# A change to a kernel

A Trainium2 kernel in Tile for eight cores. Each change is traced through the code before it is run; then its result is given, and at the end why.

## The inputs

From the reference program:

~~~python
kernel_name = 'mk_seq_preln_d2_jaxref_r8_4d83df'
~~~

The reference program's inputs, by name, type and shape, before any split over the cores:

~~~text
L0_attn_x: bfloat16 [4, 1024, 128]
L0_attn_W: bfloat16 [128, 256]
L0_ffn_Wr: bfloat16 [128, 8]
L0_ffn_br: bfloat16 [8]
L0_ffn_ln_g: bfloat16 [128]
L0_ffn_ln_b: bfloat16 [128]
L0_ffn_W1: bfloat16 [8, 128, 512]
L0_ffn_b1: bfloat16 [8, 512]
L0_ffn_W2: bfloat16 [8, 512, 128]
L0_ffn_b2: bfloat16 [8, 128]
L1_attn_wq: bfloat16 [128, 128]
L1_attn_wk: bfloat16 [128, 128]
L1_attn_wv: bfloat16 [128, 128]
L1_attn_wo: bfloat16 [128, 128]
L1_ffn_router_w: bfloat16 [128, 16]
L1_ffn_router_b: bfloat16 [16]
L1_ffn_w1: bfloat16 [16, 128, 256]
L1_ffn_b1: bfloat16 [16, 256]
L1_ffn_w2: bfloat16 [16, 256, 128]
L1_ffn_b2: bfloat16 [16, 128]
~~~

## The kernel

This version passes the check below.

~~~python
from contextlib import ExitStack
import concourse.bass as bass
import concourse.tile as tile
from concourse import mybir
from concourse.libnrt import (
    TRN2_NUM_CORES_PER_NODE,
    PhysicalAddress,
    get_dma_mask_from_physical,
    logical_to_physical_core_id,
)
from concourse.masks import make_identity
F32 = mybir.dt.float32
BF = mybir.dt.bfloat16
FP = mybir.dt.float16
ACT = mybir.ActivationFunctionType
ALU = mybir.AluOpType
AX = mybir.AxisListType
NODE = TRN2_NUM_CORES_PER_NODE
EPS = 1e-5
SCALE = float(8.0 ** 0.5)
def input_shard_spec():
    return {"L0_attn_x": (("core_a", "core_b"), None, None)}
def _arm_core(arm, rank):
    base = arm.logical - arm.logical % 8
    return logical_to_physical_core_id(base + rank, arm.node_id_4, trn_type="TRN2")
def _masks(src, dsts, widths):
    taken, out = 0, []
    for d, w in zip(dsts, widths):
        free = get_dma_mask_from_physical(src, d) & ~taken
        eng = [e for e in range(16) if free >> e & 1][:w]
        assert len(eng) == w, (src, d, w, hex(free))
        m = sum(1 << e for e in eng)
        taken |= m
        out.append(m)
    return out
def _transfer(phys, mask, sem, src, dst):
    pa = PhysicalAddress.from_phys(phys)
    return bass.RemoteDMATransfer(
        dma_engine_mask=mask,
        srcs=[src],
        dsts=[bass.Dst(dst, rid=pa.rid, pnc=pa.pnc, write_sem=sem)],
    )
def kernel(tc, ins, outs):
    nc = tc.nc
    V, S, T, G = nc.vector, nc.scalar, nc.tensor, nc.gpsimd
    groups = [list(range(8))]
    def after(a, b, why):
        tc.add_manual_dep(a.ins, b.ins.name, mybir.DependencyInfo(mybir.DependencyClass.NoSync, mybir.DependencyReason.DATA),
                          reason=why)
    with (
        tc.sbuf_pool(name="cst", bufs=1) as cst,
        tc.sbuf_pool(name="wk", bufs=1) as wk,
        tc.sbuf_pool(name="rot", bufs=2) as rot,
        tc.psum_pool(name="ps", bufs=2) as ps,
        tc.tile_pool(name="dr", bufs=1, space=bass.MemoryType.DRAM) as dr,
        ExitStack() as stack,
    ):
        zs = ExitStack()
        pz = zs.enter_context(tc.psum_pool(name="pz0", bufs=4))
        KP = [wk.tile([128, 2, 128], FP, name="KP%d" % i) for i in range(2)]
        LP = [wk.tile([128, 256], FP, name="LP%d" % i) for i in range(2)]
        KN = wk.tile([128, 4, 128], FP, name="KN")
        KT = wk.tile([128, 512], FP, name="KT")
        XD = dr.tile([2, 512, 128], F32, name="XD")
        GA = wk.tile([128, 8, 512], BF, name="GA")
        V.memset(GA[:].bitcast(F32), 0.0)
        x = ins["L0_attn_x"][0]
        half = nc.sync.partition_id() % 2
        xf = wk.tile([128, 4, 128], BF, name="xf")
        xo = wk.tile([128, 4, 128], BF, name="xo")
        nc.scalar.dma_start(out=xf[:], in_=x[0:512, :].rearrange("(t p) d -> p t d", p=128))
        nc.sync.dma_start(out=xo[:], in_=x[bass.ds(half * 512, 512), :].rearrange("(t p) d -> p t d", p=128))
        lng = cst.tile([128, 2], BF, name="lng")
        nc.scalar.dma_start(out=lng[:, 0:1], in_=ins["L0_ffn_ln_g"][:, None])
        nc.scalar.dma_start(out=lng[:, 1:2], in_=ins["L0_ffn_ln_b"][:, None])
        w0 = cst.tile([128, 256], BF, name="w0")
        nc.scalar.dma_start(out=w0[:], in_=ins["L0_attn_W"][:, :])
        b1r = cst.tile([8, 512], BF, name="b1r")
        nc.scalar.dma_start(out=b1r[:], in_=ins["L0_ffn_b1"][:, :])
        S.preload_act_table(ACT.Sigmoid)
        ident = cst.tile([128, 128], BF, name="ident")
        identf = cst.tile([128, 128], F32, name="identf")
        make_identity(nc, ident[:])
        make_identity(nc, identf[:])
        identh = cst.tile([128, 128], FP, name="identh")
        V.tensor_copy(identh[:], ident[:])
        nhalf = cst.tile([128, 8], F32, name="nhalf")
        G.memset(nhalf[:], -0.5)
        low = cst.tile([128, 128], BF, name="low")
        G.affine_select(out=low[:], in_=ident[:], pattern=[[0, 128]], compare_op=ALU.not_equal, fill=-1.0, base=-127,
                        channel_multiplier=1)
        sel = cst.tile([8, 8, 128], BF, name="sel")
        V.memset(sel[:], 0.0)
        V.tensor_copy(sel[:, :, 127], ident[0:8, 0:8])
        wr = cst.tile([128, 8], BF, name="wr")
        nc.scalar.dma_start(out=wr[:], in_=ins["L0_ffn_Wr"][:, :])
        br = cst.tile([128, 8], BF, name="br")
        nc.scalar.dma_start(out=br[:], in_=ins["L0_ffn_br"][None, :].to_broadcast([128, 8]))
        b2 = cst.tile([8, 128], BF, name="b2")
        nc.scalar.dma_start(out=b2[:], in_=ins["L0_ffn_b2"][:, :])
        W1 = cst.tile([128, 8, 512], BF, name="W1")
        W2 = cst.tile([128, 8, 4, 128], BF, name="W2")
        for q in range(4):
            e = slice(2 * q, 2 * q + 2)
            nc.sync.dma_start(out=W1[:, e, :], in_=ins["L0_ffn_W1"][e].rearrange("e d f -> d e f"))
        for q in range(4):
            e = slice(2 * q, 2 * q + 2)
            nc.sync.dma_start(out=W2[:, e], in_=ins["L0_ffn_W2"][e].rearrange("e (p c) d -> p e c d", c=4))
        aw = cst.tile([128, 4, 128], BF, name="aw")
        for i, n in enumerate(("wq", "wk", "wv", "wo")):
            nc.sync.dma_start(out=aw[:, i, :], in_=ins["L1_attn_" + n][:, :])
        rw = cst.tile([128, 16], BF, name="rw")
        nc.sync.dma_start(out=rw[:], in_=ins["L1_ffn_router_w"][:, :])
        rb = cst.tile([128, 16], BF, name="rb")
        nc.sync.dma_start(out=rb[:], in_=ins["L1_ffn_router_b"][None, :].to_broadcast([128, 16]))
        c2 = cst.tile([16, 128], BF, name="c2")
        nc.sync.dma_start(out=c2[:], in_=ins["L1_ffn_b2"][:, :])
        X1 = cst.tile([128, 16, 256], BF, name="X1")
        X1h = cst.tile([128, 16, 256], FP, name="X1h")
        X2 = cst.tile([128, 16, 2, 128], BF, name="X2")
        for q in range(4):
            e = slice(4 * q, 4 * q + 4)
            nc.sync.dma_start(out=X1[:, e, :], in_=ins["L1_ffn_w1"][e].rearrange("e d f -> d e f"))
            nc.sync.dma_start(out=X2[:, e], in_=ins["L1_ffn_w2"][e].rearrange("e (p c) d -> p e c d", c=2))
        cc = stack.enter_context(
            tc.collective(replica_groups=groups, shared_outs=[KP[0][:], LP[0][:], KP[1][:], LP[1][:], XD[:], GA[:]], sems=5))
        lngf = cst.tile([128, 1], F32, name="lngf")
        S.copy(lngf[:], lng[:, 0:1])
        Am = cst.tile([128, 128], BF, name="Am")
        S.activation(Am[:, 0:127], low[:, 0:127], ACT.Copy, scale=lngf[:])
        S.copy(Am[:, 127:128], lng[:, 1:2])
        wrc = cst.tile([128, 8], F32, name="wrc")
        X0h = cst.tile([128, 8, 512], FP, name="X0h")
        def fold0(e):
            pw = ps.tile([128, 512], F32, name="y%d" % (e % 2), bufs=1)
            T.matmul(pw[:], lhsT=Am[:], rhs=W1[:, e, :], start=True, stop=False)
            T.matmul(pw[:], lhsT=sel[:, e, :], rhs=b1r[:], start=False, stop=True)
            S.copy(X0h[:, e, :], pw[:])
        def warm(n, lhsT, rhs):
            d = pz.tile([128, 512], F32, name="z")
            return [T.matmul(d[:], lhsT=lhsT, rhs=rhs, start=True, stop=True, skip_group_check=True) for _ in range(n)]
        def stats(src, n):
            st = rot.tile([128, n, 6], F32, name="st%d" % n)
            mv = rot.tile([128, n, 2], F32, name="mv%d" % n, bufs=4)
            for t in range(n):
                V.bn_stats(out=st[:, t, :], in_=src[:, t, :])
            for t in range(n):
                V.bn_aggr(out=mv[:, t, :], in_=st[:, t, :])
            return mv
        pows = []
        def rstd_pool(mv, n):
            t = rot.tile([128, n], F32, name="ve%d" % n)
            r = rot.tile([128, n], F32, name="rp%d" % n, bufs=4)
            V.tensor_scalar(out=t[:], in0=mv[:, :, 1], scalar1=EPS, scalar2=None, op0=ALU.add)
            pows.append(G.tensor_tensor(out=r[:], in0=t[:], in1=nhalf[:, 0:n], op=ALU.pow))
            return r
        def norm(out, src, mv, r, n):
            for t in range(n):
                V.tensor_scalar(out=out[:, t, :], in0=src[:, t, :], scalar1=mv[:, t, 0:1], scalar2=r[:, t:t + 1],
                                op0=ALU.subtract, op1=ALU.mult)
        sig = []
        def gru(src, mid=None):
            mv = stats(src, 4)
            r = rstd_pool(mv, 4)
            xn = rot.tile([128, 4, 128], FP, name="xn")
            norm(xn, src, mv, r, 4)
            pt = ps.tile([128, 512], FP, name="t")
            for t in range(4):
                T.transpose(pt[:, 128 * t:128 * t + 128], xn[:, t, :], identh[:])
            if mid:
                mid()
            xT = rot.tile([128, 512], FP, name="xT")
            V.tensor_copy(xT[:], pt[:])
            hg = [pz.tile([128, 512], F32, name="z") for _ in range(2)]
            for c in range(2):
                T.matmul(hg[c][:], lhsT=w0[:, 128 * c:128 * c + 128], rhs=xT[:], start=True, stop=True)
            sg = rot.tile([128, 2, 512], FP, name="sg")
            for c in range(2):
                S.activation(sg[:, c, :], hg[c][:], ACT.Sigmoid)
            a = rot.tile([128, 512], F32, name="a")
            sig.append(S.activation(a[:], hg[1][:], ACT.Sigmoid, scale=-1.0))
            g = rot.tile([128, 512], FP, name="g1")
            V.scalar_tensor_tensor(out=g[:], in0=hg[0][:], scalar=0.5, in1=sg[:, 0, :], op0=ALU.add, op1=ALU.max)
            b = rot.tile([128, 512], FP, name="b")
            V.tensor_tensor(out=b[:], in0=g[:], in1=sg[:, 1, :], op=ALU.mult)
            return a, b
        PE = tc.manual_schedule(engines={mybir.EngineType.PE})
        PE.__enter__()
        warm(11, ident[:], ident[:, None, :].to_broadcast([128, 4, 128]))
        for e in range(3):
            fold0(e)
        def mid():
            for e in range(3, 5):
                fold0(e)
            warm(2, ident[:], W1[:, 0, :])
        af, bf = gru(xf, mid)
        ao, bo = gru(xo)
        for e in range(5, 7):
            fold0(e)
        cen = cst.tile([128, 128], F32, name="cen")
        G.tensor_scalar(out=cen[:], in0=identf[:], scalar1=1.0 / 128, scalar2=None, op0=ALU.subtract)
        two = cst.tile([128, 2], F32, name="two")
        G.memset(two[:, 0:1], 0.0)
        G.memset(two[:, 1:2], 1.0)
        epsb = cst.tile([128, 2], F32, name="epsb")
        G.memset(epsb[:, 0:1], EPS)
        G.memset(epsb[:, 1:2], EPS * EPS)
        wrf = cst.tile([128, 8], F32, name="wrf")
        G.tensor_copy(wrf[:], wr[:])
        rwf = cst.tile([128, 16], F32, name="rwf")
        G.tensor_copy(rwf[:], rw[:])
        hv = nc.gpsimd.partition_id() % 2
        flag = cst.tile([128, 1], F32, name="flag")
        flagi = G.tensor_copy(flag[:], two[:, bass.ds(hv, 1)])
        for i in pows:
            after(flagi, i, "order")
        pc = ps.tile([128, 8], F32, name="t")
        T.matmul(pc[:], lhsT=cen[:], rhs=wrf[:], start=True, stop=True)
        S.copy(wrc[:], pc[:])
        px = ps.tile([128, 512], BF, name="t")
        for t in range(4):
            T.transpose(px[:, 128 * t:128 * t + 128], xo[:, t, :], ident[:])
        xoT = wk.tile([128, 512], BF, name="xoT")
        S.copy(xoT[:], px[:])
        pc = ps.tile([128, 16], F32, name="t")
        T.matmul(pc[:], lhsT=cen[:], rhs=rwf[:], start=True, stop=True)
        rwc = cst.tile([128, 16], F32, name="rwc")
        S.copy(rwc[:], pc[:])
        fold0(7)
        PE.__exit__(None, None, None)
        hf = wk.tile([128, 512], F32, name="hf")
        V.tensor_tensor_scan(out=hf[:], data0=af[:], data1=bf[:], initial=0.0, op0=ALU.mult, op1=ALU.add)
        cr = wk.tile([128, 1], F32, name="cr")
        V.tensor_tensor(out=cr[:], in0=hf[:, 511:512], in1=flag[:], op=ALU.mult)
        lnexp = S.preload_act_table_set("natural_log_exp_and_others")
        for i in sig:
            after(lnexp, i, "table")
        def ln_act(out, in_, func, **kw):
            i = S.activation(out, in_, func, **kw)
            after(i, lnexp, "table")
            return i
        x1 = wk.tile([128, 4, 128], F32, name="x1")
        x2 = wk.tile([128, 4, 128], F32, name="x2")
        ho = wk.tile([128, 512], F32, name="ho")
        xs = wk.tile([128, 512], F32, name="xs")
        xg = wk.tile([128, 512], FP, name="xg")
        G.memset(xg[:], 1.0)
        xm = [wk.tile([128, 8, 256], FP, name="xm%d" % g) for g in range(2)]
        oT = [wk.tile([8, 256], FP, name="oT%d" % g) for g in range(2)]
        gt = [wk.tile([128, 2], F32, name="gt%d" % g) for g in range(2)]
        xsi = {}
        def pre_ffn0(g):
            c = slice(256 * g, 256 * g + 256)
            tt = slice(2 * g, 2 * g + 2)
            V.tensor_tensor_scan(out=ho[:, c], data0=ao[:, c], data1=bo[:, c],
                                 initial=cr[:] if g == 0 else ho[:, 255:256], op0=ALU.mult, op1=ALU.add)
            ph = ps.tile([128, 2, 128], F32, name="t")
            for t in range(2):
                T.transpose(ph[:, t, :], ho[:, 256 * g + 128 * t:256 * g + 128 * t + 128], identf[:])
            xsi[g] = G.tensor_tensor(out=xs[:, c], in0=ho[:, c], in1=xoT[:, c], op=ALU.add)
            V.tensor_tensor(out=x1[:, tt], in0=ph[:], in1=xo[:, tt], op=ALU.add)
            pr = ps.tile([128, 2, 8], F32, name="t")
            for t in range(2):
                T.matmul(pr[:, t, :], lhsT=xs[:, 256 * g + 128 * t:256 * g + 128 * t + 128], rhs=wrc[:], start=True, stop=True)
            mv = stats(x1[:, tt], 2)
            l0 = rot.tile([128, 2], F32, name="l0")
            ln_act(l0[:], mv[:, :, 1], ACT.Ln, bias=epsb[:, 0:1])
            l1 = rot.tile([128, 2], F32, name="l1")
            ln_act(l1[:], mv[:, :, 1], ACT.Ln, scale=1.0 + EPS, bias=epsb[:, 1:2])
            q = rot.tile([128, 2], F32, name="q")
            ln_act(q[:], l0[:], ACT.Exp, scale=-0.5)
            rr = rot.tile([128, 2], F32, name="rr")
            ln_act(rr[:], l1[:], ACT.Exp, scale=-0.5)
            lg = rot.tile([128, 2, 8], F32, name="lg")
            for t in range(2):
                V.scalar_tensor_tensor(out=lg[:, t, :], in0=pr[:, t, :], scalar=q[:, t:t + 1], in1=br[:],
                                       op0=ALU.mult, op1=ALU.add)
            mx = rot.tile([128, 2], F32, name="mx")
            V.tensor_reduce(out=mx[:], in_=lg[:], axis=AX.X, op=ALU.max)
            oh = rot.tile([128, 2, 8], FP, name="oh")
            V.tensor_tensor(out=oh[:], in0=lg[:], in1=mx[:, :, None].to_broadcast([128, 2, 8]), op=ALU.is_equal)
            xn2 = rot.tile([128, 2, 128], FP, name="xn2")
            norm(xn2, x1[:, tt], mv, rr, 2)
            pt = ps.tile([128, 256], FP, name="t")
            for t in range(2):
                T.transpose(pt[:, 128 * t:128 * t + 128], xn2[:, t, :], identh[:])
            ln_act(xg[0:127, c], pt[0:127, :], ACT.Copy)
            for i in range(2):
                pm = ps.tile([128, 4, 256], FP, name="t")
                for k in range(4):
                    for t in range(2):
                        T.transpose(pm[:, k, 128 * t:128 * t + 128],
                                    oh[:, t, 4 * i + k:4 * i + k + 1].to_broadcast([128, 128]), identh[:])
                V.tensor_tensor(out=xm[g][:, 4 * i:4 * i + 4, :], in0=xg[:, None, c].to_broadcast([128, 4, 256]), in1=pm[:],
                                op=ALU.mult)
            po = ps.tile([8, 256], FP, name="t")
            for t in range(2):
                T.transpose(po[:, 128 * t:128 * t + 128], oh[:, t, :], identh[:])
            ln_act(oT[g][:], po[:], ACT.Copy)
            V.tensor_tensor(out=lg[:], in0=lg[:], in1=mx[:, :, None].to_broadcast([128, 2, 8]), op=ALU.subtract)
            ex = rot.tile([128, 2, 8], F32, name="ex")
            ln_act(ex[:], lg[:], ACT.Exp)
            es = rot.tile([128, 2], F32, name="es")
            V.tensor_reduce(out=es[:], in_=ex[:], axis=AX.X, op=ALU.add)
            V.reciprocal(gt[g][:], es[:])
        def z0(g, e):
            z = [pz.tile([128, 2, 256], F32, name="z") for _ in range(2)]
            for c in range(4):
                T.matmul(z[c // 2][:, c % 2, :], lhsT=X0h[:, e, c::4], rhs=xm[g][:, e, :], start=True, stop=True,
                         skip_group_check=True)
            ha = rot.tile([128, 2, 256], FP, name="ha", bufs=4)
            hb = rot.tile([128, 2, 256], FP, name="hb", bufs=4)
            ln_act(ha[:], z[0][:], ACT.Relu)
            V.tensor_scalar(out=hb[:], in0=z[1][:], scalar1=0.0, scalar2=None, op0=ALU.max)
            return ha, hb
        def y0(g, e, h):
            if e == 0:
                py0.append(ps.tile([128, 2, 128], F32, name="y%d" % g, bufs=1))
            py = py0[g]
            for c in range(4):
                for t in range(2):
                    i = T.matmul(py[:, t, :], lhsT=h[c // 2][:, c % 2, 128 * t:128 * t + 128], rhs=W2[:, e, c, :],
                             start=(e == 0 and c == 0 and t == 0), stop=(e == 7 and c == 3), skip_group_check=True)
                    last0[:] = [i]
            if e == 6:
                for t in range(2):
                    T.matmul(py[:, t, :], lhsT=oT[g][:, 128 * t:128 * t + 128], rhs=b2[:], start=False, stop=False,
                             skip_group_check=True)
        py0, last0 = [], []
        def post_ffn0(g):
            tt = slice(2 * g, 2 * g + 2)
            c = slice(256 * g, 256 * g + 256)
            for t in range(2):
                V.scalar_tensor_tensor(out=x2[:, 2 * g + t, :], in0=py0[g][:, t, :], scalar=gt[g][:, t:t + 1],
                                       in1=x1[:, 2 * g + t, :], op0=ALU.mult, op1=ALU.add)
            mv = stats(x2[:, tt], 2)
            l0 = rot.tile([128, 2], F32, name="l0")
            ln_act(l0[:], mv[:, :, 1], ACT.Ln, bias=epsb[:, 0:1])
            r = rot.tile([128, 2], F32, name="rr")
            ln_act(r[:], l0[:], ACT.Exp, scale=-0.5)
            norm(KN[:, tt], x2[:, tt], mv, r, 2)
            pt = ps.tile([128, 256], FP, name="t")
            for t in range(2):
                T.transpose(pt[:, 128 * t:128 * t + 128], KN[:, 2 * g + t, :], identh[:])
            V.tensor_copy(KT[:, c], pt[:])
            for arm in tc.SwitchCoreId([mybir.EngineType.Pool], n=4 * NODE):
                me, h = arm.pa.phys, arm.logical % 2
                peer = _arm_core(arm, arm.logical % 8 ^ 1)
                m = _masks(me, [peer, peer, peer, me], [4, 4, 4, 4])
                xd = XD[h, c, :].rearrange("(t p) d -> p t d", p=128)
                cc.remote_dma_fused([
                    _transfer(peer, m[0], cc.sems[g].sem, KT[:, c], LP[g][:]),
                    _transfer(peer, m[1], cc.sems[g].sem, KN[:, tt], KP[g][:]),
                    _transfer(peer, m[2], cc.sems[2].sem, x2[:, tt], xd),
                    _transfer(me, m[3], cc.sems[2].sem, x2[:, tt], xd),
                ])
            cc.wait_inc(cc.sems[g], 8, acquire=[KP[g][:], LP[g][:]])
        Mq = wk.tile([128, 128], FP, name="Mq")
        wT = wk.tile([128, 2, 128], BF, name="wT")
        def attn_weights():
            pm = ps.tile([128, 128], F32, name="t")
            T.matmul(pm[:], lhsT=aw[:, 0, :], rhs=aw[:, 1, :], start=True, stop=True)
            ln_act(Mq[:], pm[:], ACT.Copy, scale=1.0 / SCALE)
            pw = ps.tile([128, 2, 128], BF, name="t")
            T.transpose(pw[:, 0, :], aw[:, 2, :], ident[:])
            T.transpose(pw[:, 1, :], aw[:, 3, :], ident[:])
            V.tensor_copy(wT[:], pw[:])
        pre_ffn0(0)
        units = [(g, e) for g in range(2) for e in range(8)]
        h0 = {}
        for i, u in enumerate(units):
            h0[u] = z0(*u)
            if u == (0, 2):
                pre_ffn0(1)
            if i >= 1:
                y0(*units[i - 1], h0[units[i - 1]])
            if u == (0, 4):
                attn_weights()
            if u == (1, 0):
                post_ffn0(0)
        y0(1, 7, h0[1, 7])
        for q in range(4):
            e = slice(4 * q, 4 * q + 4)
            X1b = rot.tile([128, 4, 256], BF, name="X1b")
            nc.sync.dma_start(out=X1b[:], in_=ins["L1_ffn_w1"][e, 127:128, :].rearrange("e o f -> o e f").to_broadcast([128, 4, 256]))
            after(G.tensor_tensor(out=X1h[:, e, :], in0=X1[:, e, :], in1=X1b[:], op=ALU.subtract), xsi[1], "order")
        G.dma_start(out=X1h[127:128], in_=ins["L1_ffn_b1"][None, :, :])
        xh = wk.tile([128, 512], FP, name="xh")
        G.memset(xh[:], 1.0)
        post_ffn0(1)
        cc.wait_inc(cc.sems[2], 16, acquire=[XD[:]])
        R = wk.tile([128, 4, 128], F32, name="R")
        nc.sync.dma_start(out=R[:], in_=XD[:].rearrange("h (e j) d -> (h e) j d", j=8)[:, bass.ds(half * 4, 4), :])
        QT = wk.tile([128, 512], FP, name="QT")
        x3 = wk.tile([128, 4, 128], F32, name="x3")
        x3T = wk.tile([128, 512], F32, name="x3T")
        pr3, px3 = {}, {}
        exps = []
        def query(g):
            c = slice(256 * g, 256 * g + 256)
            pq = ps.tile([128, 256], F32, name="t")
            T.matmul(pq[:], lhsT=Mq[:], rhs=KT[:, c], start=True, stop=True)
            ln_act(QT[:, c], pq[:], ACT.Copy)
        for i in warm(10, identh[:], xm[1][:, 0:2, :].rearrange("p a b -> p (a b)")):
            after(i, last0[0], "warm")
        zs.close()
        pz = stack.enter_context(tc.psum_pool(name="pz1", bufs=2))
        nm1 = wk.tile([128, 4], F32, name="nm1")
        s1 = wk.tile([128, 4], F32, name="s1")
        nm2 = wk.tile([128, 2], F32, name="nm2")
        s2 = wk.tile([128, 2], F32, name="s2")
        al = wk.tile([128, 2], F32, name="al")
        dm = wk.tile([128, 2, 2], F32, name="dm")
        YA = ps.tile([128, 2, 2, 128], F32, name="y0", bufs=1)
        YB = ps.tile([128, 2, 128], F32, name="y1", bufs=1)
        U1, U2 = YA[:, 0], YA[:, 1]
        Us = [wk.tile([128, 2, 128], FP, name="U%d" % g) for g in range(2)]
        last = {}
        sc, P, PT = {}, {}, {}
        def score(t, lo, hi):
            sc[t] = pz.tile([128, 1024], F32, name="z")
            for a, b, k in ((0, 512, KT), (512, 768, LP[0]), (768, 1024, LP[1])):
                if lo <= a and b <= hi:
                    T.matmul(sc[t][:, a:b], lhsT=QT[:, 128 * t:128 * t + 128], rhs=k[:], start=True, stop=True)
        def rowmax(t, hi):
            V.tensor_reduce(out=nm1[:, t:t + 1], in_=sc[t][:, 0:hi], axis=AX.X, op=ALU.max, negate=True)
        def expo(t, hi):
            P[t] = rot.tile([128, 8, 128], FP, name="P")
            exps.append(ln_act(P[t][:].rearrange("p a b -> p (a b)")[:, 0:hi], sc[t][:, 0:hi], ACT.Exp, bias=nm1[:, t:t + 1],
                               accum_out=s1[:, t:t + 1]))
        def flip(t, n):
            out = []
            for i in range(0, n, 4) if n == 8 else (0,):
                pp = ps.tile([128, 8, 128], FP, name="t")
                m = 4 if n == 8 else n
                for k in range(m):
                    T.transpose(pp[:, k, :], P[t][:, i + k, :], identh[:])
                out.append((pp, i, m))
            PT[t] = rot.tile([128, 8, 128], FP, name="PT")
            return out
        def flip4(t, i):
            pp = ps.tile([128, 8, 128], FP, name="t")
            for k in range(4):
                T.transpose(pp[:, k, :], P[t][:, i + k, :], identh[:])
            return pp, i, 4
        def unflip(t, pp, i, m):
            V.tensor_copy(PT[t][:, i:i + m], pp[:, 0:m])
        def values(t, n, out):
            for k in range(n):
                key = KN[:, k, :] if k < 4 else KP[(k - 4) // 2][:, k % 2, :]
                T.matmul(out, lhsT=PT[t][:, k, :], rhs=key, start=(k == 0), stop=(k == n - 1), skip_group_check=True)
        def divide(t):
            ri = rot.tile([128, 1], F32, name="rj")
            V.reciprocal(ri[:], s1[:, t:t + 1])
            V.tensor_scalar(out=Us[1][:, t - 2, :], in0=YB[:, t - 2, :], scalar1=ri[:], scalar2=None, op0=ALU.mult)
        def manual(*e):
            return tc.manual_schedule(engines={getattr(mybir.EngineType, i) for i in e})
        def residual(g):
            px = ps.tile([128, 512], F32, name="y0", bufs=1)
            for t in range(2):
                T.matmul(px[:, 128 * t:128 * t + 128], lhsT=R[:, 2 * g + t, :], rhs=identf[:], start=(t == 0), stop=False,
                         skip_group_check=True)
            px3[g] = px
        def project(g, U):
            pT = ps.tile([128, 256], F32, name="t")
            for t in range(2):
                i = T.matmul(pT[:, 128 * t:128 * t + 128], lhsT=U[:, t, :], rhs=wT[:, 1, :], start=True, stop=True)
            TT = rot.tile([128, 256], FP, name="TT")
            if g == 0:
                exps.append(S.copy(TT[:], pT[:]))
            else:
                V.tensor_copy(TT[:], pT[:])
            yield
            px = px3[g]
            pf = ps.tile([128, 2, 128], F32, name="t")
            T.matmul(pf[:].rearrange("p a b -> p (a b)"), lhsT=wT[:, 0, :], rhs=TT[:], start=True, stop=True)
            for t in range(2):
                T.matmul(px[:, 128 * t:128 * t + 128], lhsT=TT[:, 128 * t:128 * t + 128], rhs=wT[:, 0, :], start=False,
                         stop=True, skip_group_check=True)
            yield
            V.tensor_tensor(out=x3[:, 2 * g:2 * g + 2], in0=pf[:], in1=R[:, 2 * g:2 * g + 2], op=ALU.add)
        E0 = (4, 2)
        CB = [wk.tile([128, 16 - E0[g], 256], FP, name="CB%d" % g) for g in range(2)]
        cT = [wk.tile([16, 256], FP, name="cT%d" % g) for g in range(2)]
        gelu_table = []
        cws = []
        def pre_ffn1(g):
            c = slice(256 * g, 256 * g + 256)
            tt = slice(2 * g, 2 * g + 2)
            mv = stats(x3[:, tt], 2)
            px = px3[g]
            yield
            if g == 0:
                l0 = rot.tile([128, 2], F32, name="l0")
                ln_act(l0[:], mv[:, :, 1], ACT.Ln, bias=epsb[:, 0:1])
                r = rot.tile([128, 2], F32, name="rr")
                exps.append(ln_act(r[:], l0[:], ACT.Exp, scale=-0.5))
            else:
                r = rstd_pool(mv, 2)
                V.tensor_copy(x3T[:, c], px[:, 0:256])
            pr3[g] = px[:, 480:512].rearrange("p (a b) -> p a b", a=2)
            for t in range(2):
                T.matmul(pr3[g][:, t, :], lhsT=x3T[:, 256 * g + 128 * t:256 * g + 128 * t + 128], rhs=rwc[:], start=True,
                         stop=True, skip_group_check=True)
            yield
            xn3 = rot.tile([128, 2, 128], FP, name="xn3")
            norm(xn3, x3[:, tt], mv, r, 2)
            pt = ps.tile([128, 256], FP, name="t")
            for t in range(2):
                T.transpose(pt[:, 128 * t:128 * t + 128], xn3[:, t, :], identh[:])
            yield
            l3 = rot.tile([128, 2, 16], F32, name="l3")
            for t in range(2):
                V.scalar_tensor_tensor(out=l3[:, t, :], in0=pr3[g][:, t, :], scalar=r[:, t:t + 1], in1=rb[:],
                                       op0=ALU.mult, op1=ALU.add)
            m8 = rot.tile([128, 2, 8], F32, name="m8")
            if g == 0:
                V.tensor_copy(xh[0:127, c], pt[0:127, :])
                yield
            for t in range(2):
                V.max(out=m8[:, t, :], in_=l3[:, t, :])
            if g == 1:
                V.tensor_copy(xh[0:127, c], pt[0:127, :])
                yield
            mk = rot.tile([128, 2, 16], F32, name="mk")
            V.tensor_tensor(out=mk[:], in0=l3[:], in1=m8[:, :, 3:4].to_broadcast([128, 2, 16]), op=ALU.is_ge)
            V.tensor_tensor(out=l3[:], in0=l3[:], in1=m8[:, :, 0:1].to_broadcast([128, 2, 16]), op=ALU.subtract)
            yield
            th = rot.tile([128, 2, 16], F32, name="th")
            last["tanh"] = S.activation(th[:], l3[:], ACT.Tanh, scale=0.5)
            after(last["tanh"], gelu_table[0], "table")
            e3 = rot.tile([128, 2, 16], F32, name="e3")
            V.scalar_tensor_tensor(out=e3[:], in0=th[:], scalar=1.0, in1=mk[:], op0=ALU.add, op1=ALU.mult)
            V.tensor_scalar(out=th[:], in0=th[:], scalar1=-1.0, scalar2=1.0, op0=ALU.mult, op1=ALU.add)
            V.reciprocal(th[:], th[:])
            V.tensor_tensor(out=e3[:], in0=e3[:], in1=th[:], op=ALU.mult)
            yield
            s3 = rot.tile([128, 2], F32, name="s3")
            V.tensor_reduce(out=s3[:], in_=e3[:], axis=AX.X, op=ALU.add)
            V.reciprocal(s3[:], s3[:])
            cw = rot.tile([128, 2, 16], F32, name="cw")
            V.tensor_tensor(out=cw[:], in0=e3[:], in1=s3[:, :, None].to_broadcast([128, 2, 16]), op=ALU.mult)
            cws.append(cw)
            yield
            pc = ps.tile([16, 256], F32, name="t")
            for t in range(2):
                T.transpose(pc[:, 128 * t:128 * t + 128], cw[:, t, :], identf[:])
            if g == 0:
                S.copy(cT[g][:], pc[:])
            else:
                yield
                V.tensor_copy(cT[g][:], pc[:])
            a = E0[g] + 4
            CD = dr.tile([16 - a, 256], FP, name="CD%d" % g)
            nc.sync.dma_start(out=CD[:], in_=cT[g][a:16, :])
            for e in range(E0[g], a):
                nc.sync.dma_start(out=CB[g][:, e - E0[g], :], in_=cT[g][e:e + 1, None, :].to_broadcast([1, 128, 256]))
            for i, j in ((a, 8), (8, 12), (12, 16)):
                if i < j:
                    last["CB"] = nc.sync.dma_start(out=CB[g][:, i - E0[g]:j - E0[g], :],
                                                   in_=CD[None, i - a:j - a, :].to_broadcast([128, j - i, 256]))
        def table():
            gelu_table.append(S.preload_act_table_set("gelu_and_others"))
            for i in exps:
                after(gelu_table[0], i, "table")
        def z1(g, u, act=True):
            z = pz.tile([128, 2, 2, 256], F32, name="z")
            for k in range(2):
                for c in range(2):
                    T.matmul(z[:, k, c, :], lhsT=X1h[:, 2 * u + k, c::2], rhs=xh[:, 256 * g:256 * g + 256],
                             start=True, stop=True, skip_group_check=True)
            return gelu1(z) if act else z
        def gelu1(z):
            h = rot.tile([128, 2, 2, 256], FP, name="g", bufs=16)
            i = S.activation(h[:], z[:], ACT.Gelu)
            after(i, gelu_table[0], "table")
            last["gelu"] = i
            return h
        def scale1(g, u, h):
            cb = CB[g][:, 2 * u - E0[g]:2 * u - E0[g] + 2]
            (G if u in ((3, 5, 7), (3,))[g] else V).tensor_tensor(out=h[:], in0=h[:], in1=cb[:, :, None, :].to_broadcast([128, 2, 2, 256]), op=ALU.mult)
            return h
        acc = wk.tile([128, 4, 128], F32, name="acc")
        def add1(g, u, h):
            yu = ps.tile([128, 2, 2, 128], F32, name=("y1", "t")[g], bufs=(1, 2)[g])
            for k in range(2):
                for c in range(2):
                    for t in range(2):
                        T.matmul(yu[:, k, t, :], lhsT=h[:, k, c, 128 * t:128 * t + 128], rhs=X2[:, 2 * u + k, c, :],
                                 start=(k == 0 and c == 0 and t == 0), stop=(c == 1), skip_group_check=True)
            for k in range(2):
                for t in range(2):
                    yield
                    V.scalar_tensor_tensor(out=acc[:, 2 * g + t, :], in0=yu[:, k, t, :],
                                           scalar=cws[g][:, t, 2 * u + k:2 * u + k + 1],
                                           in1=(x3 if u + k == 0 else acc)[:, 2 * g + t, :], op0=ALU.mult, op1=ALU.add)
        def y1(g, u, hc, py):
            for k in range(2):
                for c in range(2):
                    for t in range(2):
                        T.matmul(py[:, t, :], lhsT=hc[:, k, c, 128 * t:128 * t + 128], rhs=X2[:, 2 * u + k, c, :],
                                 start=False, stop=(u == 7 and k == 1 and c == 1), skip_group_check=True)
        def open1(g):
            py = ps.tile([128, 2, 128], F32, name="y%d" % g, bufs=1)
            for t in range(2):
                T.matmul(py[:, t, :], lhsT=cT[g][:, 128 * t:128 * t + 128], rhs=c2[:], start=(t == 0), stop=False,
                         skip_group_check=True)
            return py
        def close1(g, py):
            x4 = rot.tile([128, 2, 128], BF, name="x4")
            V.tensor_tensor(out=x4[:], in0=py[:], in1=acc[:, 2 * g:2 * g + 2], op=ALU.add)
            c = slice(256 * g, 256 * g + 256)
            for arm in tc.SwitchCoreId([mybir.EngineType.Pool], n=4 * NODE):
                rank = arm.logical % 8
                dst = _arm_core(arm, 0)
                m = get_dma_mask_from_physical(arm.pa.phys, dst)
                eng = [e for e in range(16) if m >> e & 1][:8]
                cc.remote_dma_fused([_transfer(dst, sum(1 << e for e in eng), cc.sems[3 + g].sem,
                                               x4[:].rearrange("p a b -> p (a b)"), GA[:, rank, c])])
                if rank == 0:
                    cc.wait_inc(cc.sems[3 + g], 64, acquire=[GA[:]])
            for b in range(4):
                i = (nc.sync if b % 2 == 0 else nc.scalar).dma_start(
                    out=outs[0][b].rearrange("(e h j) d -> e h (j d)", h=2, j=4)[:, :, c], in_=GA[:, 2 * b:2 * b + 2, c])
                if b % 2 == 0:
                    after(i, last["CB"], "queue")
                elif g == 0:
                    after(i, last["gelu"], "queue")
        with manual("PE", "Activation", "DVE"):
            for g in range(2):
                query(g)
            score(0, 0, 768)
            rowmax(0, 768)
            score(1, 0, 768)
            rowmax(1, 768)
            wd = ps.tile([128, 512], F32, name="t")
            for _ in range(5):
                T.matmul(wd[:], lhsT=identh[:], rhs=KT[:], start=True, stop=True, skip_group_check=True)
            expo(0, 768)
            expo(1, 768)
            f0, = flip(0, 6)
            unflip(0, *f0)
            sb = pz.tile([128, 2, 256], F32, name="z")
            for t in range(2):
                T.matmul(sb[:, t, :], lhsT=QT[:, 128 * t:128 * t + 128], rhs=LP[1][:], start=True, stop=True)
            V.tensor_reduce(out=nm2[:], in_=sb[:], axis=AX.X, op=ALU.max, negate=True)
            f1, = flip(1, 6)
            values(0, 6, U1[:, 0, :])
            PB = rot.tile([128, 2, 2, 128], FP, name="P2", bufs=1)
            for t in range(2):
                ln_act(PB[:, t].rearrange("p a b -> p (a b)"), sb[:, t, :], ACT.Exp, bias=nm2[:, t:t + 1],
                       accum_out=s2[:, t:t + 1])
            V.tensor_tensor(out=al[:], in0=nm2[:], in1=nm1[:, 0:2], op=ALU.min)
            V.tensor_tensor(out=dm[:, 0], in0=al[:], in1=nm1[:, 0:2], op=ALU.subtract)
            V.tensor_tensor(out=dm[:, 1], in0=al[:], in1=nm2[:], op=ALU.subtract)
            exps.append(ln_act(dm[:], dm[:], ACT.Exp))
            unflip(1, *f1)
            score(2, 0, 1024)
            pb = ps.tile([128, 2, 2, 128], FP, name="t")
            for t in range(2):
                for k in range(2):
                    T.transpose(pb[:, t, k, :], PB[:, t, k, :], identh[:])
            values(1, 6, U1[:, 1, :])
            ri = rot.tile([128, 2], F32, name="ri")
            sm = rot.tile([128, 2], F32, name="sm")
            V.tensor_tensor(out=ri[:], in0=s1[:, 0:2], in1=dm[:, 0], op=ALU.mult)
            V.tensor_tensor(out=sm[:], in0=s2[:], in1=dm[:, 1], op=ALU.mult)
            PTB = rot.tile([128, 2, 2, 128], FP, name="PT2", bufs=1)
            V.tensor_copy(PTB[:], pb[:])
            for t in range(2):
                for k in range(2):
                    T.matmul(U2[:, t, :], lhsT=PTB[:, t, k, :], rhs=KP[1][:, k, :], start=(k == 0), stop=(k == 1),
                             skip_group_check=True)
            V.tensor_tensor(out=ri[:], in0=ri[:], in1=sm[:], op=ALU.add)
            V.reciprocal(ri[:], ri[:])
            V.tensor_tensor(out=dm[:], in0=dm[:], in1=ri[:, None, :].to_broadcast([128, 2, 2]), op=ALU.mult)
            rowmax(2, 1024)
            us = rot.tile([128, 2, 128], F32, name="us", bufs=1)
            for t in range(2):
                ln_act(us[:, t, :], U2[:, t, :], ACT.Copy, scale=dm[:, 1, t:t + 1])
            score(3, 0, 1024)
            expo(2, 1024)
            for t in range(2):
                V.scalar_tensor_tensor(out=Us[0][:, t, :], in0=U1[:, t, :], scalar=dm[:, 0, t:t + 1], in1=us[:, t, :],
                                       op0=ALU.mult, op1=ALU.add)
            pj = project(0, Us[0])
            next(pj)
            residual(0)
            rowmax(3, 1024)
            next(pj)
            expo(3, 1024)
            f2 = flip(2, 8)
            exps.append(S.copy(x3T[:, 0:256], px3[0][:, 0:256]))
            for _ in pj:
                pass
            for _ in range(3):
                T.matmul(YB[:].rearrange("p a b -> p (a b)"), lhsT=identh[:], rhs=KT[:, 0:256], start=True, stop=True,
                         skip_group_check=True)
            pre = pre_ffn1(0)
            next(pre)
            for f in f2:
                unflip(2, *f)
            next(pre)
            table()
            next(pre)
            PT[3] = rot.tile([128, 8, 128], FP, name="PT")
            f3a = flip4(3, 0)
            next(pre)
            z00 = z1(0, 0, False)
            next(pre)
            unflip(3, *f3a)
            values(2, 8, YB[:, 0, :])
            f3b = flip4(3, 4)
            z01 = z1(0, 1, False)
            divide(2)
            unflip(3, *f3b)
            values(3, 8, YB[:, 1, :])
            residual(1)
            next(pre)
            divide(3)
            next(pre)
        hs = [[], []]
        def take(it, n=99):
            for _ in range(n):
                next(it, None)
        with manual("DVE"):
            hs[0].append(gelu1(z00))
            pj = project(1, Us[1])
            next(pj)
            hs[0].append(gelu1(z01))
            hs[0].append(z1(0, 2))
            take(pj)
            hs[0].append(z1(0, 3))
            pre1 = pre_ffn1(1)
            next(pre1)
            next(pre1)
            take(pre)
            ad = add1(0, 0, hs[0][0])
            next(ad)
            hs[0].append(z1(0, 4))
            take(ad, 2)
            next(pre1)
            hs[0].append(z1(0, 5))
            next(pre1)
            hs[0].append(z1(0, 6))
            next(pre1)
            take(ad)
            next(pre1)
            hs[0].append(z1(0, 7))
            after(last["gelu"], last["tanh"], "order")
            ad = add1(0, 1, hs[0][1])
            next(ad)
            hc = {2: scale1(0, 2, hs[0][2]), 3: scale1(0, 3, hs[0][3])}
            next(pre1)
            next(pre1)
            take(ad, 2)
            take(pre1)
            take(ad)
            for u in range(4):
                hs[1].append(z1(1, u))
            ad = add1(1, 0, hs[1][0])
            next(ad)
            p0 = open1(0)
            hc.update({u: scale1(0, u, hs[0][u]) for u in (5, 7, 4)})
            y1(0, 2, hc[2], p0)
            hs[1].append(z1(1, 4))
            y1(0, 4, hc[4], p0)
            hs[1].append(z1(1, 5))
            y1(0, 3, hc[3], p0)
            hs[1].append(z1(1, 6))
            y1(0, 6, scale1(0, 6, hs[0][6]), p0)
            take(ad)
            hs[1].append(z1(1, 7))
            y1(0, 5, hc[5], p0)
            hd = {u: scale1(1, u, hs[1][u]) for u in (1, 2)}
            y1(0, 7, hc[7], p0)
            close1(0, p0)
            py = open1(1)
            hc = {u: scale1(1, u, hs[1][u]) for u in (3, 4, 5, 6, 7)}
            hc.update(hd)
            for u in (1, 2, 4, 5, 3, 6, 7):
                y1(1, u, hc[u], py)
        close1(1, py)
~~~

## The check

Each version is built for the chip and then run in the instruction-level simulator with its race detector on. The run must end, and the outputs must be finite and agree with the reference within bounds. A version can fail by a data race, a semaphore race, a deadlock, NaN or inf, wrong values, a read of memory that it has not written, or a refusal by the build. The simulator fills memory that was never written with NaN and refuses most reads of bytes that still belong to an earlier tile. Tile gives a tile its slot at its first write; tiles of one tag take their slots in the order in which the code first writes them, while other ready work may be reordered; a deadlock over slots is found when the kernel is built.

## Change 1, to the kernel above

~~~diff
--- before.py
+++ after.py
@@ -346,7 +346,7 @@
             for arm in tc.SwitchCoreId([mybir.EngineType.Pool], n=4 * NODE):
                 me, h = arm.pa.phys, arm.logical % 2
                 peer = _arm_core(arm, arm.logical % 8 ^ 1)
-                m = _masks(me, [peer, peer, peer, me], [4, 4, 4, 4])
+                m = _masks(me, [peer, peer, peer, me], [8, 4, 2, 2])
                 xd = XD[h, c, :].rearrange("(t p) d -> p t d", p=128)
                 cc.remote_dma_fused([
                     _transfer(peer, m[0], cc.sems[g].sem, KT[:, c], LP[g][:]),
@@ -354,7 +354,7 @@
                     _transfer(peer, m[2], cc.sems[2].sem, x2[:, tt], xd),
                     _transfer(me, m[3], cc.sems[2].sem, x2[:, tt], xd),
                 ])
-            cc.wait_inc(cc.sems[g], 8, acquire=[KP[g][:], LP[g][:]])
+            cc.wait_inc(cc.sems[g], 12, acquire=[KP[g][:], LP[g][:]])
         Mq = wk.tile([128, 128], FP, name="Mq")
         wT = wk.tile([128, 2, 128], BF, name="wT")
         def attn_weights():
@@ -388,7 +388,7 @@
         xh = wk.tile([128, 512], FP, name="xh")
         G.memset(xh[:], 1.0)
         post_ffn0(1)
-        cc.wait_inc(cc.sems[2], 16, acquire=[XD[:]])
+        cc.wait_inc(cc.sems[2], 8, acquire=[XD[:]])
         R = wk.tile([128, 4, 128], F32, name="R")
         nc.sync.dma_start(out=R[:], in_=XD[:].rearrange("h (e j) d -> (h e) j d", j=8)[:, bass.ds(half * 4, 4), :])
         QT = wk.tile([128, 512], FP, name="QT")
@@ -619,10 +619,9 @@
                                                x4[:].rearrange("p a b -> p (a b)"), GA[:, rank, c])])
                 if rank == 0:
                     cc.wait_inc(cc.sems[3 + g], 64, acquire=[GA[:]])
-            for b in range(4):
-                i = (nc.sync if b % 2 == 0 else nc.scalar).dma_start(
-                    out=outs[0][b].rearrange("(e h j) d -> e h (j d)", h=2, j=4)[:, :, c], in_=GA[:, 2 * b:2 * b + 2, c])
-                if b % 2 == 0:
+            for k, q in enumerate((nc.sync, nc.scalar)):
+                i = q.dma_start(out=outs[0].rearrange("b (e h j) d -> e h b (j d)", h=2, j=4)[:, k, :, c], in_=GA[:, k::2, c])
+                if k == 0:
                     after(i, last["CB"], "queue")
                 elif g == 0:
                     after(i, last["gelu"], "queue")
~~~

### Trace

1. Hunks in order.
 - `_masks(me, [peer, peer, peer, me], [4, 4, 4, 4])` becomes widths `[8, 4, 2, 2]`. This changes the engine masks of the four transfers KT→LP, KN→KP, x2→peer XD and x2→own XD, and the increments on `sems[g]` and `sems[2]`.
 - `cc.wait_inc(cc.sems[g], 8, ...)` becomes 12.
 - `cc.wait_inc(cc.sems[2], 16, ...)` becomes 8.
 - The four output DMAs of `close1`, two on sync and two on scalar, become two DMAs, one per queue. Each takes one half index `k`, reads `GA[:, k::2, c]` and writes all four batches.

2. How many increments does one transfer give? In the kernel that passes, `sems[g]` receives two transfers of width 4 and waits for 8. `sems[3 + g]` receives one transfer of width 8 from each of eight ranks and waits for 64. `sems[2]` receives widths 4 and 4 in each of two groups and waits for 16. All three fit one increment per engine in the mask. This agrees with the Trainium skill's DMA page, where each participating engine's last descriptor posts a strongly ordered +1 that lands after that engine's data.

3. `sems[g]` under the new widths. For g=0 the peer sends KT on 8 engines and KN on 4, so 12 arrive on `sems[0]`, and the wait is 12. For g=1 it is again 12, on `sems[1]`. No other transfer names these two semaphores, because XD uses `sems[2]` and GA uses `sems[3]` and `sems[4]`. Can 12 be met early by a mix of increments? The total is exactly 12, so the wait passes only when every engine of both transfers has finished. LP[g] and KP[g] are then complete.

4. `sems[2]`. For g=0 a core receives 2 from the peer (`m[2]`) and 2 from itself (`m[3]`). For g=1 it receives the same, giving 8 in all. The single wait is 8, after `post_ffn0(1)`. Again the total equals the wait, so a subset cannot meet it. The load of R from XD, `XD[:].rearrange(...)`, still comes after an acquire of the whole XD. The XD quarters written are `XD[h, c, :]`, with h own or the peer's and c one of two halves. Four disjoint regions cover [2, 512, 128].

5. Do the masks exist? `_masks` takes `free = get_dma_mask_from_physical(src, d) & ~taken` and asserts `len(eng) == w`. The old run drew 4+4+4 = 12 engines from the peer's mask and then 4 for itself out of what was left. The new one draws 8+4+2 = 14 from the peer's mask and 2 for itself. Total demand is 16 in both.
 With a full 16-bit mask the old picks are 0–3, 4–7, 8–11 and 12–15. The new ones are 0–7, 8–11, 12–13 and 14–15. Engines 14 and 15 were already in the own-core mask in that reading.
 Could the peer's mask hold only 12 or 13 bits? The helper's body is not printed. The passing kernel establishes at least 12, and the peer is `logical % 8 ^ 1`, the neighbouring core. A mask of 12 or 13 out of 16 is not indicated by any line. This stays a small residue.

6. Is the split of bytes legal at these widths? KT[:, c] has 128 partitions, over 8 engines 16 each. KN[:, tt] is on 4, 32 each. x2[:, tt] has 128 partitions of two 512-byte rows, 256 runs over 2 engines, 128 each where it was 64. All widths divide 128. The transfers grow slower on 2 engines, which is time only, because R waits for its semaphore. The source x2 is not rewritten later, and neither are KT and KN, so a longer read meets no later write.

7. The output view. `outs[0][b]` was cut as "(e h j) d" with h=2, j=4 into [e, h, 512]. XD holds 1024 rows seen as `(h e)` = 128 by j=8, of which a core takes 4, so 1024 = 128·2·4 and e=128. The new "b (e h j) d -> e h b (j d)" gives [128, 2, 4, 512]. `[:, k, :, c]` gives [128, 4, 256]. j and d are adjacent, so (j d) merges with unit step. The batch stride simply becomes its own dimension.
 The source `GA[:, k::2, c]` picks ranks k, k+2, k+4, k+6, giving [128, 4, 256].

8. Element check. Formerly out[b, e, h] came from rank 2b+h. Now k=0, entry b=1 reads rank 2 and writes batch 1, h=0, and the old b=1 wrote the same from rank 2. For k=1, b=3: rank 7 to batch 3, h=1, as before. All 8 ranks are covered once per g, and c covers columns 0:256 and then 256:512. The two DMAs of one g write disjoint rows by h, so no destination byte is named twice.

9. Ordering of the output reads. Rank 0 still executes `cc.wait_inc(cc.sems[3 + g], 64, acquire=[GA[:]])` before them. The g=0 reads touch columns 0:256 while g=1 remote writes land in 256:512. Does the wider step k::2 overlap those columns? Per rank row of 512, each run is 256 long from offset 0, so it does not. On other ranks GA holds the memset zeros, so nothing unwritten is read. The innermost run stays 512 contiguous bytes, with partitions as dim 0 on the SBUF side.

10. Manual dependencies. The k=0 DMA on sync follows `last["CB"]`. The k=1 DMA on scalar follows `last["gelu"]` only for g=0. Both predecessors were issued earlier in the text, and no edge points backwards, so no cycle is added.

11. Weighing. Semaphore totals match their waits at 12, 12 and 8; the output map is identical element by element. The riskiest new access is the load of R from XD on the reduced count, closed by 2+2 in each of two groups equalling the wait of 8. The only open point is the 14 engines drawn from the peer's mask. The forecast is that the version passes.

Verdict before the run: it passes the check (chance of passing: 89 in 100).

### Result

The version passed the check.

## Why change 1 passed

A near version failed with a semaphore race:

~~~text
concourse.bass_interp.WorkerRaceCondition: Worker process crashed during simulation: 1 (exit code 1)
Worker 1 raised bass_rust.SemaphoreRace: PE (I-4306) waits for semaphore $101 collective_0_88 >= 8, which can be met by core 1 (I-702) (incremented it to 8) and also by core 1 (I-702) (incremented it to 8), core 1 (I-702) (incremented it to 12): on hardware the wait may pass after either.
~~~

From that version to this one:

~~~diff
--- before.py
+++ after.py
@@ -355,5 +355,5 @@
                     _transfer(me, m[3], cc.sems[2].sem, x2[:, tt], xd),
                 ])
-            cc.wait_inc(cc.sems[g], 8, acquire=[KP[g][:], LP[g][:]])
+            cc.wait_inc(cc.sems[g], 12, acquire=[KP[g][:], LP[g][:]])
         Mq = wk.tile([128, 128], FP, name="Mq")
         wT = wk.tile([128, 2, 128], BF, name="wT")
@@ -389,5 +389,5 @@
         G.memset(xh[:], 1.0)
         post_ffn0(1)
-        cc.wait_inc(cc.sems[2], 16, acquire=[XD[:]])
+        cc.wait_inc(cc.sems[2], 8, acquire=[XD[:]])
         R = wk.tile([128, 4, 128], F32, name="R")
         nc.sync.dma_start(out=R[:], in_=XD[:].rearrange("h (e j) d -> (h e) j d", j=8)[:, bass.ds(half * 4, 4), :])
~~~

The change holds because each announced count equals everything its semaphore can receive. The rule, from the code and the message: a transfer adds one per engine in its mask, and a wait below the total can be met by different subsets, unless the increments it does not count are ordered after the wait or after the increments it counts. The place most likely to break was `cc.wait_inc(cc.sems[g], 12, acquire=[KP[g][:], LP[g][:]])`. KT→LP now runs on 8 engines and KN→KP on 4, so 12 arrive on each of `sems[0]` and `sems[1]`, and no other transfer names them.

The near version had the widths `[8, 4, 2, 2]` but kept 8. Its message shows exactly that: a PE instruction, which reads buffers under `acquire=`, waits for `>= 8`, and one sender's I-702 takes the semaphore to 8 and to 12. The 8 of the KT transfer alone could release a reader of KP. Raising it to 12 leaves no proper subset.

On `sems[2]`, 2 from the peer and 2 from the core itself, in two groups, give 8, the new count. The near version still announced 16, a total that 8 increments never reach; its run stopped at the race first, so that fault was not run.

The pass also shows that the mask helper yields the engines asked for.

On a chip. No chip run of this version is shown, and a pass in the simulator leaves that open.

The trace in hindsight. The forecast was right. Steps 2 to 4 decided it: 8+4 = 12, and (2+2)·2 = 8, each equal to its wait. Step 9 has one false phrase: "Rank 0 still executes `cc.wait_inc(cc.sems[3 + g], 64, acquire=[GA[:]])`". By default it executes nothing; it announces the count, and the later reads of GA wait for 64. The order claimed there survives. Step 5 left the mask helper's body open; the result settles that 14 engines towards the peer and 2 for the core itself are found in the simulated placement.

To carry over. When the engine masks of remote transfers change, re-add the widths per semaphore over all transfers and groups, and check that each announced count equals the total, or that every increment it leaves out is ordered after the wait or after the increments it counts.
